# A change to a kernel

A Trainium2 kernel in raw Bass. Each change is traced through the code before it is run; then its result is given, and at the end why.

## The inputs

The reference program's inputs, by name, type and shape:

~~~text
x: float32 [3125, 16]
src: int32 [103125]
dst: int32 [103125]
edge_attr_13: float32 [103125, 13]
edge_type_8: int32 [103125]
L0_gnn_edge_emb: float32 [8, 256]
L0_gnn_w_ih: float32 [48, 16]
L0_gnn_w_hh: float32 [48, 16]
L0_gnn_b_ih: float32 [48]
L0_gnn_b_hh: float32 [48]
L1_gnn_fnet_w1: float32 [13, 32]
L1_gnn_fnet_b1: float32 [32]
L1_gnn_fnet_w2: float32 [32, 256]
L1_gnn_fnet_b2: float32 [256]
L1_gnn_gru_w_ih: float32 [48, 16]
L1_gnn_gru_w_hh: float32 [48, 16]
L1_gnn_gru_b_ih: float32 [48]
L1_gnn_gru_b_hh: float32 [48]
L2_gnn_W1: float32 [8, 16, 16]
L2_gnn_root1: float32 [16, 16]
L2_gnn_b1: float32 [16]
L2_gnn_W2: float32 [8, 16, 16]
L2_gnn_root2: float32 [16, 16]
L2_gnn_b2: float32 [16]
L3_gnn_W1: float32 [16, 64]
L3_gnn_b1: float32 [64]
L3_gnn_W2: float32 [64, 64]
L3_gnn_b2: float32 [64]
L3_gnn_W3: float32 [64, 16]
L3_gnn_b3: float32 [16]
~~~

## The kernel

This version passes the check below. Parts that the changes do not touch are left out, as marked.

~~~python
import concourse.bass as bass
from concourse import mybir
from contextlib import ExitStack
P = 128
N = 3125
E = 103125
F = 16
R = 8
A = 13
H1 = 32
H3 = 64
Q = 25
PN = N // Q
C = 24
NI = 17
J = 2 * NI * C
EP = P * J
ZROW = EP
G = 4
NG = C // G
MATVEC_GROUPS = 2
HI, LO = 98, 32
S = 9
PARTS = ((0, 9), (9, 8), (17, 8))
CX = 16
ROUND = 1.5 * 2 ** 23
KT = 102
T = 5
GRU = 4 * F
TAB = R * F
EPS = 1e-5
def build(nc, x_in, src_in, dst_in, typ_in, attr_in, w_type, w_gru0, w_net1, b_net1, w_net2, w_gru1, w_rel1,
# ... lines 33 to 35 left out
    ALU = mybir.AluOpType
    ACT = mybir.ActivationFunctionType
    X = mybir.AxisListType.X
    ctx = ExitStack()
    with ctx:
        def sb(name, shape, dt=f32):
            return ctx.enter_context(nc.sbuf_tensor(name, shape, dt))
        def sem(name):
            return ctx.enter_context(nc.semaphore(name))
        table16 = nc.dram_tensor("table16", (N, F), f32).ap()
        tableR = nc.dram_tensor("tableR", (N * R, F), f32).ap()
        table64 = nc.dram_tensor("table64", (N, H3), f32).ap()
        sums16 = nc.dram_tensor("sums16", (EP + 1, F), f32).ap()
        sums64 = nc.dram_tensor("sums64", (EP + 1, H3), f32).ap()
        counts = nc.dram_tensor("counts", (HI * LO,), f32).ap()
        keys = nc.dram_tensor("keys", (J, P), f16).ap()
        hiddens = nc.dram_tensor("hiddens", (2 * NI, 3, H1, 4, C * P // 4), bf16).ap()
        hots = nc.dram_tensor("hots", (2 * NI, P, CX * 3 * P // 2), bf16).ap()
# ... lines 54 to 56 left out
        typed = sb("typed", [P, J], i32)
        keeps = sb("keeps", [P, 2 * NI, F, 1 + C], bf16)
        norm = sb("norm", [P, J])
        slot = [sb(f"slot{h}", [P, C], i32) for h in range(2)]
        rows2 = sb("rows2", [P, 2, C * H3])
        msg2 = sb("msg2", [P, 2, H3 * (1 + C)])
        run2 = sb("run2", [P, 2, H3 * (1 + C)])
        flat2 = sb("flat2", [P, 2, C * H3])
        rows = [rows2[:, h, :].rearrange("p (j f) -> p j f", f=H3) for h in range(2)]
        msg = [msg2[:, h, :].rearrange("p (f j) -> p f j", f=H3) for h in range(2)]
        run = [run2[:, h, :].rearrange("p (f j) -> p f j", f=H3) for h in range(2)]
# ... lines 68 to 72 left out
        x3r = sb("x3r", [PN, Q, F])
        hot_src2 = sb("hot_src2", [P, 2, CX * 3 * P // 2], bf16)
        hot_src = [hot_src2[:, h, :].bitcast(f8) for h in range(2)]
        pick = sb("pick", [P, CX, S])
        rmask = sb("rmask", [P, CX, R])
        attr2 = sb("attr2", [P, 2, C * P])
        hid = [attr2[0:3 * H1 + 1, h, 0:C * P // 2].bitcast(bf16) for h in range(2)]
        prod = sb("prod", [P, G, F, F])
        relu = prod[:, 0:3, :, :].rearrange("p a b c -> p (a b c)")
        ident = sb("ident", [P, P])
        below = sb("below", [P, P])
        above = sb("above", [P, P])
        ones = sb("ones", [P, P])
        hi_i = sb("hi_i", [P, HI], bf16)
        lo_i = sb("lo_i", [P, LO], bf16)
        pn_i = sb("pn_i", [P, PN])
        q_i = sb("q_i", [P, Q])
        part_i = sb("part_i", [P, 3])
        carry_p = sb("carry_p", [P, PN])
        carry_q = sb("carry_q", [P, Q])
        by_type = attr2[:, 0, 0:12 * TAB].rearrange("p (c r f) -> p c r f", c=12, r=R)
        by_type_t = [attr2[:, 1, 512 * k:512 * (k + 1)] for k in range(2)]
        keys_b = [attr2[:, h, 2048:2048 + CX * P // 2].bitcast(f16) for h in range(2)]
        keys_t = sb("keys_t", [KT, J // KT, P], f16)
        spread = sb("spread", [P, P])
        zero_b = sb("zero_b", [P, HI], bf16)
        dhi = sb("dhi", [P, J], bf16)
        dlo = sb("dlo", [P, J], bf16)
        def part(buf, n):
            return buf[:, :, :].rearrange("p a b -> p (a b)")[:, n * J:(n + 1) * J]
        is_r, fwd, bwd = (part(rows2, n) for n in range(3))
        nkeep, mfirst, mlast = (part(run2, n) for n in range(3))
        srcf, src_p, src_t = (part(msg2, n) for n in range(3))
        keep, di = part(flat2, 0), part(flat2, 1).bitcast(i32)
        dstf = flat2[:, :, :].rearrange("p a b -> p (a b)")[:, 2 * J:3 * J + 2]
# ... lines 108 to 124 left out
        def by_slot(name, n, k=1):
            whole = sb(name, [P, k * Q * n])
            return [whole[0:PN, i * Q * n:(i + 1) * Q * n].rearrange("p (q n) -> p q n", n=n) for i in range(k)], whole
# ... lines 128 to 152 left out
        ps = ctx.enter_context(nc.psum_tensor("ps", [P, 8 * 512], f32))
        edge_w = [ps[:, 1024 * h:1024 * (h + 1)] for h in range(2)]
        hid_ps = [ps[:, 1024 * h:1024 * (h + 1)].rearrange("p (a n) -> p a n", a=2)[:, :, 0:C * P // 8]
                  for h in range(2)]
        lin_ps = ps[0:PN, 0:1536].rearrange("p (t n) -> p t n", n=256)
        tr_ps = ps[:, 2048:3072].rearrange("p (t n) -> p t n", n=128)
        carry_ps = ps[0:PN, 0:4 * 512]
        hist_ps = ps[0:HI, 3072:3072 + LO]
        misc_ps = ps[:, 3584:4096]
        turn_ps = [ps[:, 2048 + 512 * k:2560 + 512 * k] for k in range(2)]
        typed_ps = [ps[:, 3072 + 256 * k:3328 + 256 * k] for k in range(2)]
        keys_ps = ps[0:KT, 0:1024].rearrange("a (k e) -> a k e", e=P)
        def slots_ps(p, g):
            if p.gx == 4:
                return ps[:, 1024 * (g % 2):1024 * (g % 2) + 1024].rearrange("p (c n) -> p c n", c=4)[:, :, 0:S * F]
            at = 3072 + 512 * (g % 2)
            return ps[:, at:at + 3 * S * F].rearrange("p (c n) -> p c n", c=3)
        s_edges, s_x, s_weights, s_attr_w, s_zero = (sem(n) for n in
            ("s_edges", "s_x", "s_weights", "s_attr_w", "s_zero"))
        s_const = sem("s_const")
        s_dve = sem("s_dve")
        s_act = sem("s_act")
        s_act_in = sem("s_act_in")
# ... lines 176 to 183 left out
        e_scanned = sem("e_scanned")
# ... lines 185 to 191 left out
        e_picks = sem("e_picks")
        e_picked = sem("e_picked")
        e_by_type = sem("e_by_type")
        e_turned = sem("e_turned")
# ... lines 196 to 203 left out
        e_w = sem("e_w")
        e_w_used = sem("e_w_used")
# ... lines 206 to 209 left out
        NB = 2 * NI
        class Pass:
            def __init__(self, table, index, sums, width, kind, gx, groups, before, typed_w=None):
                self.table, self.index, self.sums, self.width = table, index, sums, width
                self.kind, self.gx, self.ng, self.typed_w = kind, gx, groups, typed_w
                self.cx = gx * groups
                self.cp = C - self.cx
                self.is_typed = typed_w is not None and groups > 0
                b = before
                self.number = b.number + 1 if b else 0
                self.blocks = self.number * NB
                self.steps = self.number * NI
                self.split_no = (b.split_no if b else 0) + (1 if groups else 0)
                self.got_at = b.got_at + NI * b.cp * 16 if b else 0
                self.hot_at = b.hot_at + (16 * NI if b.ng else 0) if b else 0
                self.pick_at = b.pick_at + NB * b.ng if b else 0
                self.type_at = b.type_at + (NB * b.ng if b.is_typed else 0) if b else 0
                self.net_at = b.net_at + (NB * NG if b.kind == "matvec" else 0) if b else 0
                self.attr_at = b.attr_at + (NI if b.kind == "matvec" else 0) if b else 0
        PASSES = []
        for args in ((tableR, typed, sums16, F, "plain", 4, 0, None),
                     (table16, src, sums16, F, "matvec", 3, MATVEC_GROUPS, None),
                     (table16, src, sums16, F, "matvec", 3, MATVEC_GROUPS, None),
                     (tableR, typed, sums16, F, "norm", 4, 3, 1),
                     (tableR, typed, sums16, F, "norm", 4, 3, 2),
                     (table16, src, sums16, F, "plain", 4, 4, None),
                     (table64, src, sums64, H3, "plain", 4, 0, None),
                     (table16, src, sums16, F, "plain", 4, 4, None)):
            PASSES.append(Pass(*args[:7], PASSES[-1] if PASSES else None, args[7]))
        hist_in, hist_used = sem("hist_in"), sem("hist_used")
        class Lin:
            def __init__(self, number, w, k, n):
                self.w, self.k, self.n = w, k, n
                self.at = number * T
        l_staged = sem("l_staged")
        l_turned = sem("l_turned")
# ... lines 246 to 252 left out
        def steps(eng, count, body):
            body(0, True, False)
            with eng.Fori(1, count - 1) as t:
                body(t, False, False)
            body(count - 1, False, True)
        def reused(t, n, buffers):
            return not (isinstance(t, int) and t == 0) or n >= buffers
        block = ctx.enter_context(nc.Block())
        @block.sync
        def _(sp):
# ... lines 263 to 269 left out
            for to, fro in ((wg0, w_gru0), (wn1, w_net1), (bn1, b_net1), (wn2, w_net2), (wg1, w_gru1), (wr1, w_rel1),
                            (wr2, w_rel2), (wc1, w_gcn1), (wc2, w_gcn2), (wc3, w_gcn3), (ws[1], w_rel1s), (ws[2], w_rel2s)):
                sp.dma_start(to[:, :], fro).then_inc(s_weights, 16)
            sp.dma_start(b3[:, :], b_gcn3.rearrange("(a f) -> a f", a=1).broadcast_to([PN, F])).then_inc(s_weights, 16)
            sp.wait_ge(s_const, 1)
            sp.dma_start(sums16[EP:EP + 1, :], zero[0:1, 0:F]).then_inc(s_zero, 16)
            sp.dma_start(sums64[EP:EP + 1, :], zero[0:1, :]).then_inc(s_zero, 16)
            def store_table(n, to, fro):
                sp.wait_ge(s_tab_in, n + 1)
                sp.dma_start(to.rearrange("(p q a) f -> p q (a f)", p=PN, q=Q), fro).then_inc(s_tab, 16)
            def attr_load(b, h):
                at = attr_in.rearrange("a j p -> a (j p)")
                sp.dma_start(attr[h], at[:, bass.ds(b * (C * P), C * P)]).then_inc(e_attr[h], 16)
            def hid_load(b, h):
                sp.dma_start(hid[h][0:3 * H1, :],
                             hiddens[bass.ds(b, 1), :, :, :, :].rearrange("b d i k n -> (b d i) (k n)")).then_inc(e_hid_in[h], 16)
            def turn(first):
                if not first:
                    sp.sem_inc(s_turn["sp"], 1)
            def hot_load(p, b, h):
                sp.dma_start(hot_src2[:, h, 0:p.cx * 3 * P // 2],
                             hots[bass.ds(b, 1), :, (CX - p.cx) * 3 * P // 2:].rearrange("b p n -> p (b n)")).then_inc(e_hot[h], 16)
            def keys_load(b, h):
                at = keys.rearrange("j e -> (j e)")
                fro = at[bass.ds(b * (C * P) + (C - CX) * P, CX * P)].rearrange("(a n) -> a n", a=1)
                sp.dma_start(keys_b[h], fro.broadcast_to([P, CX * P])).then_inc(k_b[h], 16)
            def edge_pass(p):
                w = p.width
                sums = p.sums[0:EP, :].rearrange("(p j) f -> p (j f)", p=P)
                if p.kind == "matvec":
                    hid_load(0, 0)
                    hid_load(1, 1)
                if p.ng:
                    hot_load(p, 0, 0)
                    hot_load(p, 1, 1)
                if p.number == 0:
                    keys_load(0, 0)
                    sp.wait_ge(s_tab, 16)
                    attr_load(0, 0)
                    attr_load(1, 1)
                def body(t, first, final):
                    for h in range(2):
                        more = not (final and h == 1)
                        if p.kind == "matvec" and not final:
                            sp.wait_ge(e_w, t * (2 * NG) + (p.net_at + (h + 1) * NG))
                            turn(first)
                            hid_load(t * 2 + (h + 2), h)
                        if p.ng and not final:
                            sp.wait_ge(e_picks, t * (2 * p.ng) + (p.pick_at + (h + 1) * p.ng))
                            turn(first)
                            hot_load(p, t * 2 + (h + 2), h)
                        if p.number == 0:
                            if more:
                                if not (first and h == 0):
                                    sp.wait_ge(k_hot, t * 2 + h)
                                    turn(first)
                                keys_load(t * 2 + (h + 1), 1 - h)
                            sp.wait_ge(k_hot, t * 2 + (h + 1))
                            sp.dma_start(hots[bass.ds(t * 2 + h, 1), :, :].rearrange("b p n -> p (b n)"),
                                         hot_src2[:, h, :]).then_inc(k_stored[h], 16)
                            if not final:
                                sp.wait_ge(e_hid_ps, t * 2 + (h + 1))
                                turn(first)
                                attr_load(t * 2 + (h + 2), h)
                            sp.wait_ge(e_hid3, t * 2 + (h + 1))
                            turn(first)
                            for k in range(4):
                                sp.dma_start(
                                    hiddens[bass.ds(t * 2 + h, 1), :, :, k, :].rearrange("b d i n -> (b i) d n"),
                                    hid3[h][k * H1:(k + 1) * H1, :, :]).then_inc(e_hid_stored[h], 16)
                        sp.wait_ge(e_flat, t * 2 + (p.blocks + h + 1))
                        sp.dma_start(sums[:, bass.ds((t * 2 + h) * (C * w), C * w)],
                                     flat[h][:, 0:C * w]).then_inc(e_stored[h], 16)
                steps(sp, NI, body)
                if p.number == 0:
                    for h in range(2):
                        sp.wait_ge(k_stored[h], 16 * NI)
                        sp.wait_ge(e_hid_stored[h], 64 * NI)
# ... lines 348 to 365 left out
        def _(pool):
# ... lines 367 to 387 left out
            for p in PASSES:
                pool.wait_ge(s_tab, 16 * (p.number + 1))
                def body(t, first, final):
                    for h in range(2):
                        pool.wait_ge(e_slots, t * 2 + (p.blocks + h + 1))
                        if not first:
                            pool.sem_inc(s_turn["pool"], 1)
                        for c in range(p.cp):
                            pool.indirect_dma_start(
                                out=rows[h][:, c, 0:p.width], out_offset=None, in_=p.table[:, :],
                                in_offset=bass.IndirectOffsetOnAxis(ap=slot[h][:, c:c + 1], axis=0)
                            ).then_inc(e_got[h], 16)
# ... lines 400 to 411 left out
        def _(act):
            done = [0]
            def activate(o, i, fn):
                done[0] += 1
                act.wait_ge(s_act_in, done[0])
                nc.scalar.activation(o, i, fn).then_inc(s_act, 1)
            def edge_pass(p):
                w = p.width
                def body(t, first, final):
                    for h in range(2):
                        if p.number == 0:
                            act.wait_ge(e_hid_ps, t * 2 + (h + 1))
                            if not (first and h == 0):
                                act.wait_ge(e_hid3, t * 2 + h)
                            nc.scalar.activation(relu.rearrange("p (a n) -> p a n", a=2), hid_ps[h], ACT.Relu,
                                                 bias=bn1[:, 0:1]).then_inc(e_hid, 1)
                        if p.is_typed:
                            for g in range(p.ng):
                                n = p.type_at + h * p.ng + g
                                act.wait_ge(e_turned, t * (2 * p.ng) + (n + 1))
                                if reused(t, n, 2):
                                    act.wait_ge(e_typed, t * (2 * p.ng) + (n - 1))
                                nc.scalar.activation(by_type_t[(h * p.ng + g) % 2], turn_ps[(h * p.ng + g) % 2],
                                                     ACT.Copy).then_inc(e_left, 1)
                        act.wait_ge(e_scanned, t * 2 + (p.blocks + h + 1))
                        if not first:
                            act.wait_ge(e_stored[h], (t + p.steps) * 16)
                        nc.scalar.activation(
                            flat[h][:, 0:C * w].rearrange("p (j f) -> p f j", f=w),
                            run[h][:, 0:w, 1:1 + C], ACT.Copy).then_inc(e_flat, 1)
                steps(act, NI, body)
            def product(l):
                def body(g, first, final):
                    act.wait_ge(l_turned, g + (l.at + 1))
                    if not first:
                        act.wait_ge(l_made, g + l.at)
                    nc.scalar.activation(lt5[0:l.k, :, :], tr_ps[0:l.k, 0:T, 0:PN], ACT.Copy).then_inc(l_left, 1)
                steps(act, T, body)
            def root():
                activate(col[:, 1, :], col[:, 0, :], ACT.Sqrt)
            def gru(l):
                product(l)
                activate(tmp[:, :, 0:2 * F], lin[:, :, 0:2 * F], ACT.Sigmoid)
                activate(y[:, :, :], tmp2[:, :, 0:F], ACT.Tanh)
# ... lines 456 to 484 left out
        def _(pe):
            pe.wait_ge(s_const, 12)
            def product(l):
                def body(g, first, final):
                    pe.wait_ge(l_staged, g + (l.at + 1))
                    if not first:
                        pe.sem_inc(s_turn["pe"], 1)
                    for k in range(T):
                        i = nc.tensor.transpose(tr_ps[0:l.k, k, 0:PN], st5[:, k, 0:l.k], ident[0:PN, 0:PN])
                    i.then_inc(l_turned, 1)
                    pe.wait_ge(l_left, g + (l.at + 1))
                    if not first:
                        pe.sem_inc(s_turn["pe"], 1)
                        pe.wait_ge(l_copied, g + l.at)
                        pe.sem_inc(s_turn["pe"], 1)
                    for k in range(T):
                        i = nc.tensor.matmul(lin_ps[:, k, 0:l.n], lt5[0:l.k, k, :], l.w[:, :],
                                             start=True, stop=True)
                    i.then_inc(l_made, 1)
                steps(pe, T, body)
            def carries(p):
                pe.wait_ge(e_last, p.number + 1)
                n = Q * p.width
                for k in range(0, n, 512):
                    m = min(512, n - k)
                    i = nc.tensor.matmul(carry_ps[:, k:k + m], carry_p[:, :], msg2[:, 0, k:k + m],
                                         start=True, stop=True)
                i.then_inc(e_carried, 1)
            def turn(first):
                if not first:
                    pe.sem_inc(s_turn["pe"], 1)
            def histogram_pass(p):
                nc.tensor.matmul(hist_ps, zero_b[:, :], zero_b[:, 0:LO], start=True, stop=False)
                def body(t, first, final):
                    for h in range(2):
                        pe.wait_ge(e_attr[h], t * 16 + 16)
                        turn(first)
                        if not first:
                            pe.wait_ge(e_hid, t * 2 + (h - 1))
                            turn(first)
                        n = C * P // 8
                        for k in range(4):
                            for m in range(2):
                                at = (2 * k + m) * n
                                i = nc.tensor.matmul(hid_ps[h][k * H1:(k + 1) * H1, m, :], wn1[:, :],
                                                     attr[h][:, at:at + n], start=True, stop=True)
                        i.then_inc(e_hid_ps, 1)
                        pe.wait_ge(hist_in, t * 2 + (h + 1))
                        if not first:
                            pe.sem_inc(s_turn["pe"], 1)
                        for c in range(C):
                            i = nc.tensor.matmul(hist_ps, hot_hi[h][:, c, :], hot_lo[h][:, c, :],
                                                 start=False, stop=False)
                        i.then_inc(hist_used, 1)
                steps(pe, NI, body)
                nc.tensor.matmul(hist_ps, zero_b[:, :], zero_b[:, 0:LO], start=False, stop=True).then_inc(s_hist, 1)
            def picks(p, t, h, g, first):
                n = h * p.ng + g
                if g == 0:
                    pe.wait_ge(e_hot[h], t * 16 + (p.hot_at + 16))
                    turn(first)
                if reused(t, p.pick_at + n, 2):
                    pe.wait_ge(e_picked, t * (2 * p.ng) + (p.pick_at + n - 1))
                    turn(first)
                o = slots_ps(p, n)
                for c in range(p.gx):
                    k = 0
                    for j, (q0, qn) in enumerate(PARTS):
                        at = ((g * p.gx + c) * 3 + j) * P
                        for d in range(3):
                            i = nc.tensor.matmul(o[:, c, 0:qn * F], hot_src[h][0:PN, at:at + P],
                                                 x3[:, d, q0:q0 + qn, :].rearrange("p q f -> p (q f)"),
                                                 start=(k == 0), stop=(k == 8), skip_group_check=True)
                            k += 1
                i.then_inc(e_picks, 1)
            def pick_pass(p):
                pe.wait_ge(e_x3, p.split_no)
                for g in range(p.ng):
                    picks(p, 0, 0, g, True)
                def next_picks(t, h, g, first, final):
                    if h == 0:
                        picks(p, t, 1, g, first)
                    elif not final:
                        picks(p, t + 1, 0, g, first)
                def typed_part(t, h, g, first):
                    n = h * p.ng + g
                    pe.wait_ge(e_by_type, t * (2 * p.ng) + (p.type_at + n + 1))
                    turn(first)
                    if reused(t, p.type_at + n, 2):
                        pe.wait_ge(e_left, t * (2 * p.ng) + (p.type_at + n - 1))
                        turn(first)
                    for c in range(p.gx):
                        i = nc.tensor.transpose(turn_ps[n % 2][:, c * P:(c + 1) * P],
                                                by_type[:, g * p.gx + c, :, :].rearrange("p r f -> p (r f)"), ident[:, :])
                    i.then_inc(e_turned, 1)
                def typed_product(t, h, g, first):
                    n = h * p.ng + g
                    pe.wait_ge(e_left, t * (2 * p.ng) + (p.type_at + n + 1))
                    turn(first)
                    for c in range(p.gx):
                        k = (g * p.gx + c) * F
                        i = nc.tensor.matmul(typed_ps[h][:, k:k + F], by_type_t[n % 2][:, c * P:(c + 1) * P],
                                             ws[p.typed_w][:, :], start=True, stop=True)
                    i.then_inc(e_typed, 1)
                def edge_matrices(t, h, g, first):
# ... lines 590 to 593 left out
                    if reused(t, n, 2):
                        pe.wait_ge(e_w_used, t * (2 * NG) + (n - 1))
                        turn(first)
                    for c in range(G):
                        at = (g * G + c) * P
                        for d in range(3):
                            i = nc.tensor.matmul(edge_w[g % 2][:, c * F * F:(c + 1) * F * F], hid[h][:, at:at + P],
                                                 wn23[:, d, :], start=(d == 0), stop=(d == 2), skip_group_check=True)
                    i.then_inc(e_w, 1)
                def body(t, first, final):
                    for h in range(2):
                        if p.kind == "matvec":
                            for g in range(NG):
                                if g % 2 == 0 and g // 2 < p.ng:
                                    next_picks(t, h, g // 2, first, final)
                                edge_matrices(t, h, g, first)
                        else:
                            for g in range(p.ng):
                                next_picks(t, h, g, first, final)
                                if p.is_typed:
                                    typed_part(t, h, g, first)
                                    if g:
                                        typed_product(t, h, g - 1, first)
                            if p.is_typed:
                                typed_product(t, h, p.ng - 1, first)
# ... lines 619 to 660 left out
        def _(dve):
            chain = {"n": 0, "t": None, "per": 0}
            def link(i):
                i.then_inc(s_dve, 1)
                chain["n"] += 1
                v = chain["n"]
                if chain["t"] is not None:
                    v = chain["t"] * chain["per"] + (v - chain["per"])
                dve.wait_ge(s_dve, v)
            def chained_steps(count, body):
                at = chain["n"]
                body(0, True, False)
                per = chain["n"] - at
                with dve.Fori(1, count - 1) as t:
                    chain["t"], chain["per"] = t, per
                    body(t, False, False)
                assert chain["n"] == at + 2 * per
                chain["t"] = None
                chain["n"] = at + (count - 1) * per
                body(count - 1, False, True)
            V = nc.vector
            asked = [0]
            def activated():
                asked[0] += 1
                dve.wait_ge(s_act, asked[0])
            def product(l, bias=True):
                def body(g, first, final):
                    if not first:
                        dve.wait_ge(l_turned, g + l.at)
                    V.tensor_scalar(st5[:, :, 0:l.k], state[:, bass.ds(g * T, T), 0:l.k], 1.0, None,
                                    ALU.mult).then_inc(l_staged, 1)
                    dve.wait_ge(l_made, g + (l.at + 1))
                    V.tensor_scalar(lin[:, bass.ds(g * T, T), 0:l.n], lin_ps[:, 0:T, 0:l.n], 1.0, None,
                                    ALU.mult).then_inc(l_copied, 1)
                steps(dve, T, body)
                dve.wait_ge(l_copied, l.at + T)
            def fill_slot(p, b, h):
                V.tensor_scalar(slot[h][:, :], p.index[:, bass.ds(b * C, C)], 0, None,
                                ALU.add).then_inc(e_slots, 1)
            def masks(p, b):
                at = b * C + p.cp
                if p.is_typed:
                    V.tensor_tensor(rmask[:, 0:p.cx, :], typ[:, bass.ds(at, p.cx)].unsqueeze(2).broadcast_to([P, p.cx, R]),
                                    q_i[:, 0:R].unsqueeze(1).broadcast_to([P, p.cx, R]), ALU.is_equal)
                link(V.tensor_tensor(pick[:, 0:p.cx, :], slot_of[:, bass.ds(at, p.cx)].unsqueeze(2).broadcast_to([P, p.cx, S]),
                                     q_i[:, 0:S].unsqueeze(1).broadcast_to([P, p.cx, S]), ALU.is_equal))
            def pick_rows(p, t, h, g):
                n = h * p.ng + g
                c0 = g * p.gx
                m = prod[:, :, :, :].rearrange("p c o i -> p (c o i)")[:, 0:p.gx * S * F].rearrange(
                    "p (c q f) -> p c q f", c=p.gx, q=S)
                dve.wait_ge(e_picks, t * (2 * p.ng) + (p.pick_at + n + 1))
                link(V.tensor_tensor(m, slots_ps(p, n).rearrange("p c (q f) -> p c q f", q=S),
                                     pick[:, c0:c0 + p.gx, :].unsqueeze(3).broadcast_to([P, p.gx, S, F]), ALU.mult))
                V.tensor_reduce(rows[h][:, p.cp + c0:p.cp + c0 + p.gx, 0:F], m.rearrange("p c q f -> p c f q"),
                                X, ALU.add).then_inc(e_picked, 1)
                dve.wait_ge(e_picked, t * (2 * p.ng) + (p.pick_at + n + 1))
                if p.is_typed:
                    if reused(t, p.type_at + n, p.ng):
                        dve.wait_ge(e_turned, t * (2 * p.ng) + (p.type_at + n + 1 - p.ng))
                    V.tensor_tensor(by_type[:, c0:c0 + p.gx, :, :],
                                    rows[h][:, p.cp + c0:p.cp + c0 + p.gx, 0:F].unsqueeze(2).broadcast_to([P, p.gx, R, F]),
                                    rmask[:, c0:c0 + p.gx, :].unsqueeze(3).broadcast_to([P, p.gx, R, F]),
                                    ALU.mult).then_inc(e_by_type, 1)
                    if g == p.ng - 1:
                        dve.wait_ge(e_by_type, t * (2 * p.ng) + (p.type_at + n + 1))
            def edge_pass(p, extra=None):
                w = p.width
                link(V.memset(run[1][:, 0:w, C:C + 1], 0.0))
                fill_slot(p, 0, 0)
                fill_slot(p, 1, 1)
                if p.ng:
                    masks(p, 0)
                    for g in range(p.ng):
                        pick_rows(p, 0, 0, g)
                def body(t, first, final):
                    for h in range(2):
                        nt, nh = (t, 1) if h == 0 else (t + 1, 0)
                        more = p.ng and not (final and h == 1)
                        if extra:
                            extra(t, h, first, final)
                        if more:
                            masks(p, t * 2 + (h + 1))
                            if p.kind != "matvec":
                                for g in range(p.ng):
                                    pick_rows(p, nt, nh, g)
                        m = msg[h]
                        if p.cp:
                            dve.wait_ge(e_got[h], t * (16 * p.cp) + (p.got_at + 16 * p.cp))
                        cols = C
                        if p.is_typed:
                            cols = p.cp
                            dve.wait_ge(e_typed, t * (2 * p.ng) + (p.type_at + (h + 1) * p.ng))
                            V.tensor_tensor(
                                m[:, 0:F, 1 + p.cp:1 + C],
                                typed_ps[h][:, 0:p.cx * F].rearrange("p (j f) -> p f j", f=F),
                                norm[:, bass.ds((t * 2 + h) * C + p.cp, p.cx)].unsqueeze(1).broadcast_to([P, F, p.cx]),
                                ALU.mult)
                        if p.kind == "plain":
                            link(V.tensor_copy(m[:, 0:w, 1:1 + cols],
                                               rows[h][:, 0:cols, 0:w].rearrange("p j f -> p f j")))
                        elif p.kind == "norm":
                            link(V.tensor_tensor(
                                m[:, 0:w, 1:1 + cols], rows[h][:, 0:cols, 0:w].rearrange("p j f -> p f j"),
                                norm[:, bass.ds((t * 2 + h) * C, cols)].unsqueeze(1).broadcast_to([P, w, cols]), ALU.mult))
                        else:
                            for g in range(NG):
                                if more and g % 2 == 0 and g // 2 < p.ng:
                                    pick_rows(p, nt, nh, g // 2)
                                n = p.net_at + h * NG + g + 1
                                dve.wait_ge(e_w, t * (2 * NG) + n)
                                link(V.tensor_tensor(
                                    prod[:, :, :, :],
                                    edge_w[g % 2].rearrange("p (c o i) -> p c o i", c=G, o=F),
                                    rows[h][:, g * G:(g + 1) * G, 0:F].unsqueeze(2).broadcast_to([P, G, F, F]),
                                    ALU.mult))
                                V.tensor_reduce(
                                    m[:, 0:F, 1 + g * G:1 + (g + 1) * G].rearrange("p f j -> p j f"),
                                    prod[:, :, :, :], X, ALU.add).then_inc(e_w_used, 1)
                                dve.wait_ge(e_w_used, t * (2 * NG) + n)
                        if not final:
                            fill_slot(p, t * 2 + (h + 2), h)
                        link(V.tensor_copy(m[:, 0:w, 0:1], run[1 - h][:, 0:w, C:C + 1]))
                        if not first:
                            dve.wait_ge(e_flat, t * 2 + (p.blocks + h - 1))
                        for k in range(w // F):
                            i = V.tensor_tensor_scan(
                                run[h][:, k * F:(k + 1) * F, :].rearrange("p f j -> p (f j)"),
                                keeps[:, bass.ds(t * 2 + h, 1), :, :].rearrange("p b f j -> p (b f j)"),
                                m[:, k * F:(k + 1) * F, :].rearrange("p f j -> p (f j)"), 0.0, ALU.mult, ALU.add)
                            if k + 1 < w // F:
                                link(i)
                        i.then_inc(e_scanned, 1)
                        dve.wait_ge(e_scanned, t * 2 + (p.blocks + h + 1))
                chained_steps(NI, body)
                V.tensor_tensor(msg2[:, 0, 0:Q * w].rearrange("p (q f) -> p q f", f=w),
                                run[1][:, 0:w, C].unsqueeze(1).broadcast_to([P, Q, w]),
                                carry_q[:, :].unsqueeze(2).broadcast_to([P, Q, w]), ALU.mult).then_inc(e_last, 1)
            def split(v):
                left = v
                for d in range(3):
                    link(V.tensor_copy(x3[:, d, :, :], left))
                    if d < 2:
                        link(V.tensor_tensor(x3r[:, :, :], left, x3[:, d, :, :], ALU.subtract))
                        left = x3r[:, :, :]
                dve.sem_inc(e_x3, 1)
            def div_mod(v, p_, q_):
                link(V.tensor_scalar(p_, v, float(-(Q // 2)), 1.0 / Q, ALU.add, ALU.mult))
                link(V.tensor_scalar(p_, p_, ROUND, None, ALU.add))
                link(V.tensor_scalar(p_, p_, -ROUND, None, ALU.add))
                link(V.scalar_tensor_tensor(q_, p_, -float(Q), v, ALU.mult, ALU.add))
            def node_sums(p, o):
                w = p.width
                dve.wait_ge(e_ends, 16 * Q * (p.number + 1))
                dve.wait_ge(e_carried, p.number + 1)
                link(V.tensor_tensor(o, ends[:, :, 0:w],
                                     carry_ps[:, 0:Q * w].rearrange("p (q f) -> p q f", f=w), ALU.add))
            def per_node(a, w):
                return a.unsqueeze(2).broadcast_to([PN, Q, w])
            def inverse_root():
                dve.sem_inc(s_act_in, 1)
                activated()
                link(V.reciprocal(col[:, 2, :], col[:, 1, :]))
                link(V.tensor_tensor(col[:, 2, :], col[:, 2, :], col[:, 0, :], ALU.mult))
                link(V.tensor_tensor(col[:, 2, :], col[:, 2, :], col[:, 1, :], ALU.add))
                link(V.tensor_scalar(col[:, 2, :], col[:, 2, :], 0.5, None, ALU.mult))
                link(V.reciprocal(col[:, 1, :], col[:, 2, :]))
            def layer_norm(o, i):
                link(V.tensor_reduce(col[:, 0, :], i, X, ALU.add))
                link(V.tensor_scalar(col[:, 0, :], col[:, 0, :], 1.0 / F, None, ALU.mult))
                link(V.tensor_tensor(tmp[:, :, 0:F], i, per_node(col[:, 0, :], F), ALU.subtract))
                link(V.tensor_tensor(tmp2[:, :, 0:F], tmp[:, :, 0:F], tmp[:, :, 0:F], ALU.mult))
                link(V.tensor_reduce(col[:, 0, :], tmp2[:, :, 0:F], X, ALU.add))
                link(V.tensor_scalar(col[:, 0, :], col[:, 0, :], 1.0 / F, EPS, ALU.mult, ALU.add))
                inverse_root()
                link(V.tensor_tensor(o, tmp[:, :, 0:F], per_node(col[:, 1, :], F), ALU.mult))
# ... lines 837 to 908 left out
            link(V.reciprocal(norm[:, :], norm[:, :]))
            def hot_rows(t, h, first, final):
                if not first:
                    dve.wait_ge(hist_used, t * 2 + (h - 1))
# ... lines 913 to 917 left out
                V.tensor_tensor(hot_lo[h][:, :, :],
                                dlo[:, bass.ds((t * 2 + h) * C, C)].unsqueeze(2).broadcast_to([P, C, LO]),
                                lo_i[:, :].unsqueeze(1).broadcast_to([P, C, LO]), ALU.is_equal).then_inc(hist_in, 1)
                for j in range(3):
                    i = V.tensor_scalar(hot_src[h].rearrange("p (c j e) -> p c j e", c=CX, j=3)[:, :, j, :],
# ... lines 923 to 1026 left out
def kernel(**inputs):
# ... lines 1028 to 1033 left out
    def gru_weights(w_ih, w_hh, b_ih, b_hh):
        w = np.zeros((2 * F + 2, GRU), np.float32)
        w[0:F, 0:3 * F] = w_ih.T
        w[F:2 * F, 0:2 * F] = w_hh.T[:, 0:2 * F]
        w[F:2 * F, 3 * F:] = w_hh.T[:, 2 * F:]
        w[2 * F, 0:3 * F] = b_ih
        w[2 * F + 1, 0:2 * F] = b_hh[0:2 * F]
        w[2 * F + 1, 3 * F:] = b_hh[2 * F:]
        return w
    def rel_weights(w, root, bias):
        o = np.zeros((F + 1, TAB + F), np.float32)
        o[0:F, 0:TAB] = w.transpose(1, 0, 2).reshape(F, TAB)
        o[0:F, TAB:] = root
        o[F, TAB:] = bias
        return o
    def by_out(w):
        return w.reshape(-1, F, F).transpose(0, 2, 1).reshape(-1, F * F)
# ... lines 1051 to 1074 left out
    args = [nc.dram_tensor(k, v.shape, mybir.dt.from_np(v.dtype), kind="ExternalInput").ap() for k, v in arrays.items()]
    out = nc.dram_tensor("out_0", (N, F), mybir.dt.float32, kind="ExternalOutput").ap()
    build(nc, *args, out)
    return run(nc, [arrays], core_ids=[0]).results[0]["out_0"]
~~~

## The check

Each version is built for the chip and then run in the instruction-level simulator with its race detector on. The run must end, and the outputs must be finite and agree with the reference within bounds. A version can fail by a data race, a semaphore race, a deadlock, NaN or inf, wrong values, a read of memory that it has not written, or a refusal by the build. The simulator fills memory that was never written with NaN and refuses most reads of bytes that still belong to an earlier tile.

## Change 1, to the kernel above

~~~diff
--- before.py
+++ after.py
@@ -78,6 +78,8 @@
         attr2 = sb("attr2", [P, 2, C * P])
         hid = [attr2[0:3 * H1 + 1, h, 0:C * P // 2].bitcast(bf16) for h in range(2)]
         prod = sb("prod", [P, G, F, F])
+        prods = [prod[:, :, :, :].rearrange("p a b c -> p (a b c)")] + [
+            msg2[:, h, F * (1 + C):F * (1 + C) + G * F * F] for h in range(2)]
         relu = prod[:, 0:3, :, :].rearrange("p a b c -> p (a b c)")
         ident = sb("ident", [P, P])
         below = sb("below", [P, P])
@@ -90,7 +92,7 @@
         part_i = sb("part_i", [P, 3])
         carry_p = sb("carry_p", [P, PN])
         carry_q = sb("carry_q", [P, Q])
-        by_type = attr2[:, 0, 0:12 * TAB].rearrange("p (c r f) -> p c r f", c=12, r=R)
+        by_type = attr2[:, 0, 0:CX * TAB].rearrange("p (c r f) -> p c r f", c=CX, r=R)
         by_type_t = [attr2[:, 1, 512 * k:512 * (k + 1)] for k in range(2)]
         keys_b = [attr2[:, h, 2048:2048 + CX * P // 2].bitcast(f16) for h in range(2)]
         keys_t = sb("keys_t", [KT, J // KT, P], f16)
@@ -164,9 +166,10 @@
         keys_ps = ps[0:KT, 0:1024].rearrange("a (k e) -> a k e", e=P)
         def slots_ps(p, g):
             if p.gx == 4:
-                return ps[:, 1024 * (g % 2):1024 * (g % 2) + 1024].rearrange("p (c n) -> p c n", c=4)[:, :, 0:S * F]
-            at = 3072 + 512 * (g % 2)
-            return ps[:, at:at + 3 * S * F].rearrange("p (c n) -> p c n", c=3)
+                at = 1024 * (g % p.buffers)
+                return ps[:, at:at + 1024].rearrange("p (c n) -> p c n", c=4)[:, :, 0:S * F]
+            bank = (0, 1, 2, 3, 7)[g % 5] if p.is_typed else 4 + g % 4
+            return ps[:, 512 * bank:512 * bank + 3 * S * F].rearrange("p (c n) -> p c n", c=3)
         s_edges, s_x, s_weights, s_attr_w, s_zero = (sem(n) for n in
             ("s_edges", "s_x", "s_weights", "s_attr_w", "s_zero"))
         s_const = sem("s_const")
@@ -215,6 +218,8 @@
                 self.cx = gx * groups
                 self.cp = C - self.cx
                 self.is_typed = typed_w is not None and groups > 0
+                self.buffers = 5 if self.is_typed else 4
+                assert 2 * groups % self.buffers == 0
                 b = before
                 self.number = b.number + 1 if b else 0
                 self.blocks = self.number * NB
@@ -230,8 +235,8 @@
         for args in ((tableR, typed, sums16, F, "plain", 4, 0, None),
                      (table16, src, sums16, F, "matvec", 3, MATVEC_GROUPS, None),
                      (table16, src, sums16, F, "matvec", 3, MATVEC_GROUPS, None),
-                     (tableR, typed, sums16, F, "norm", 4, 3, 1),
-                     (tableR, typed, sums16, F, "norm", 4, 3, 2),
+                     (tableR, typed, sums16, F, "norm", 3, 5, 1),
+                     (tableR, typed, sums16, F, "norm", 3, 5, 2),
                      (table16, src, sums16, F, "plain", 4, 4, None),
                      (table64, src, sums64, H3, "plain", 4, 0, None),
                      (table16, src, sums16, F, "plain", 4, 4, None)):
@@ -310,14 +315,14 @@
                 def body(t, first, final):
                     for h in range(2):
                         more = not (final and h == 1)
+                        if p.ng and not final:
+                            sp.wait_ge(e_picks, t * (2 * p.ng) + (p.pick_at + (h + 1) * p.ng))
+                            turn(first)
+                            hot_load(p, t * 2 + (h + 2), h)
                         if p.kind == "matvec" and not final:
                             sp.wait_ge(e_w, t * (2 * NG) + (p.net_at + (h + 1) * NG))
                             turn(first)
                             hid_load(t * 2 + (h + 2), h)
-                        if p.ng and not final:
-                            sp.wait_ge(e_picks, t * (2 * p.ng) + (p.pick_at + (h + 1) * p.ng))
-                            turn(first)
-                            hot_load(p, t * 2 + (h + 2), h)
                         if p.number == 0:
                             if more:
                                 if not (first and h == 0):
@@ -543,8 +548,8 @@
                 if g == 0:
                     pe.wait_ge(e_hot[h], t * 16 + (p.hot_at + 16))
                     turn(first)
-                if reused(t, p.pick_at + n, 2):
-                    pe.wait_ge(e_picked, t * (2 * p.ng) + (p.pick_at + n - 1))
+                if reused(t, n, p.buffers):
+                    pe.wait_ge(e_picked, t * (2 * p.ng) + (p.pick_at + n + 1 - p.buffers))
                     turn(first)
                 o = slots_ps(p, n)
                 for c in range(p.gx):
@@ -667,6 +672,15 @@
                 if chain["t"] is not None:
                     v = chain["t"] * chain["per"] + (v - chain["per"])
                 dve.wait_ge(s_dve, v)
+            def mark(i):
+                i.then_inc(s_dve, 1)
+                chain["n"] += 1
+                v = chain["n"]
+                if chain["t"] is not None:
+                    v = chain["t"] * chain["per"] + (v - chain["per"])
+                return v
+            def after(v):
+                dve.wait_ge(s_dve, v)
             def chained_steps(count, body):
                 at = chain["n"]
                 body(0, True, False)
@@ -680,6 +694,7 @@
                 body(count - 1, False, True)
             V = nc.vector
             asked = [0]
+            sums_of = {}
             def activated():
                 asked[0] += 1
                 dve.wait_ge(s_act, asked[0])
@@ -704,26 +719,59 @@
                                     q_i[:, 0:R].unsqueeze(1).broadcast_to([P, p.cx, R]), ALU.is_equal)
                 link(V.tensor_tensor(pick[:, 0:p.cx, :], slot_of[:, bass.ds(at, p.cx)].unsqueeze(2).broadcast_to([P, p.cx, S]),
                                      q_i[:, 0:S].unsqueeze(1).broadcast_to([P, p.cx, S]), ALU.is_equal))
-            def pick_rows(p, t, h, g):
+            def products(p, u):
+                if u >= 3:
+                    after(sums_of[u - 3])
+                return prods[u % 3]
+            def pick_mult(p, t, h, g, u):
                 n = h * p.ng + g
                 c0 = g * p.gx
-                m = prod[:, :, :, :].rearrange("p c o i -> p (c o i)")[:, 0:p.gx * S * F].rearrange(
-                    "p (c q f) -> p c q f", c=p.gx, q=S)
+                o = products(p, u)[:, 0:p.gx * S * F].rearrange("p (c q f) -> p c q f", c=p.gx, q=S)
                 dve.wait_ge(e_picks, t * (2 * p.ng) + (p.pick_at + n + 1))
-                link(V.tensor_tensor(m, slots_ps(p, n).rearrange("p c (q f) -> p c q f", q=S),
-                                     pick[:, c0:c0 + p.gx, :].unsqueeze(3).broadcast_to([P, p.gx, S, F]), ALU.mult))
-                V.tensor_reduce(rows[h][:, p.cp + c0:p.cp + c0 + p.gx, 0:F], m.rearrange("p c q f -> p c f q"),
-                                X, ALU.add).then_inc(e_picked, 1)
+                V.tensor_tensor(o, slots_ps(p, n).rearrange("p c (q f) -> p c q f", q=S),
+                                pick[:, c0:c0 + p.gx, :].unsqueeze(3).broadcast_to([P, p.gx, S, F]),
+                                ALU.mult).then_inc(e_picked, 1)
+            def pick_sum(p, t, h, g, u):
+                n = h * p.ng + g
+                c0 = p.cp + g * p.gx
                 dve.wait_ge(e_picked, t * (2 * p.ng) + (p.pick_at + n + 1))
+                sums_of[u] = mark(V.tensor_reduce(
+                    rows[h][:, c0:c0 + p.gx, 0:F],
+                    prods[u % 3][:, 0:p.gx * S * F].rearrange("p (c q f) -> p c f q", c=p.gx, q=S), X, ALU.add))
+            def spread_types(p, t, h, g, u):
+                n = h * p.ng + g
+                c0 = g * p.gx
+                if reused(t, n, p.ng):
+                    dve.wait_ge(e_turned, t * (2 * p.ng) + (p.type_at + n + 1 - p.ng))
+                after(sums_of[u])
+                V.tensor_tensor(by_type[:, c0:c0 + p.gx, :, :],
+                                rows[h][:, p.cp + c0:p.cp + c0 + p.gx, 0:F].unsqueeze(2).broadcast_to([P, p.gx, R, F]),
+                                rmask[:, c0:c0 + p.gx, :].unsqueeze(3).broadcast_to([P, p.gx, R, F]),
+                                ALU.mult).then_inc(e_by_type, 1)
+            def pick_block(p, t, h):
+                for g in range(p.ng):
+                    pick_mult(p, t, h, g, g)
+                    if g >= 1:
+                        pick_sum(p, t, h, g - 1, g - 1)
+                    if p.is_typed and g >= 2:
+                        spread_types(p, t, h, g - 2, g - 2)
+                pick_sum(p, t, h, p.ng - 1, p.ng - 1)
                 if p.is_typed:
-                    if reused(t, p.type_at + n, p.ng):
-                        dve.wait_ge(e_turned, t * (2 * p.ng) + (p.type_at + n + 1 - p.ng))
-                    V.tensor_tensor(by_type[:, c0:c0 + p.gx, :, :],
-                                    rows[h][:, p.cp + c0:p.cp + c0 + p.gx, 0:F].unsqueeze(2).broadcast_to([P, p.gx, R, F]),
-                                    rmask[:, c0:c0 + p.gx, :].unsqueeze(3).broadcast_to([P, p.gx, R, F]),
-                                    ALU.mult).then_inc(e_by_type, 1)
-                    if g == p.ng - 1:
-                        dve.wait_ge(e_by_type, t * (2 * p.ng) + (p.type_at + n + 1))
+                    spread_types(p, t, h, p.ng - 2, p.ng - 2)
+                    spread_types(p, t, h, p.ng - 1, p.ng - 1)
+                    dve.wait_ge(e_by_type, t * (2 * p.ng) + (p.type_at + (h + 1) * p.ng))
+            def net_mult(p, t, h, g, u):
+                n = p.net_at + h * NG + g + 1
+                o = products(p, u).rearrange("p (c o i) -> p c o i", c=G, o=F)
+                dve.wait_ge(e_w, t * (2 * NG) + n)
+                V.tensor_tensor(o, edge_w[g % 2].rearrange("p (c o i) -> p c o i", c=G, o=F),
+                                rows[h][:, g * G:(g + 1) * G, 0:F].unsqueeze(2).broadcast_to([P, G, F, F]),
+                                ALU.mult).then_inc(e_w_used, 1)
+            def net_sum(p, t, h, g, u):
+                dve.wait_ge(e_w_used, t * (2 * NG) + (p.net_at + h * NG + g + 1))
+                sums_of[u] = mark(V.tensor_reduce(
+                    msg[h][:, 0:F, 1 + g * G:1 + (g + 1) * G].rearrange("p f j -> p j f"),
+                    prods[u % 3].rearrange("p (c o i) -> p c o i", c=G, o=F), X, ALU.add))
             def edge_pass(p, extra=None):
                 w = p.width
                 link(V.memset(run[1][:, 0:w, C:C + 1], 0.0))
@@ -731,8 +779,7 @@
                 fill_slot(p, 1, 1)
                 if p.ng:
                     masks(p, 0)
-                    for g in range(p.ng):
-                        pick_rows(p, 0, 0, g)
+                    pick_block(p, 0, 0)
                 def body(t, first, final):
                     for h in range(2):
                         nt, nh = (t, 1) if h == 0 else (t + 1, 0)
@@ -742,9 +789,11 @@
                         if more:
                             masks(p, t * 2 + (h + 1))
                             if p.kind != "matvec":
-                                for g in range(p.ng):
-                                    pick_rows(p, nt, nh, g)
+                                pick_block(p, nt, nh)
                         m = msg[h]
+                        if not (first and h == 0):
+                            dve.wait_ge(e_scanned, t * 2 + (p.blocks + h))
+                        mark(V.tensor_copy(m[:, 0:w, 0:1], run[1 - h][:, 0:w, C:C + 1]))
                         if p.cp:
                             dve.wait_ge(e_got[h], t * (16 * p.cp) + (p.got_at + 16 * p.cp))
                         cols = C
@@ -764,23 +813,25 @@
                                 m[:, 0:w, 1:1 + cols], rows[h][:, 0:cols, 0:w].rearrange("p j f -> p f j"),
                                 norm[:, bass.ds((t * 2 + h) * C, cols)].unsqueeze(1).broadcast_to([P, w, cols]), ALU.mult))
                         else:
+                            u = 0
                             for g in range(NG):
-                                if more and g % 2 == 0 and g // 2 < p.ng:
-                                    pick_rows(p, nt, nh, g // 2)
-                                n = p.net_at + h * NG + g + 1
-                                dve.wait_ge(e_w, t * (2 * NG) + n)
-                                link(V.tensor_tensor(
-                                    prod[:, :, :, :],
-                                    edge_w[g % 2].rearrange("p (c o i) -> p c o i", c=G, o=F),
-                                    rows[h][:, g * G:(g + 1) * G, 0:F].unsqueeze(2).broadcast_to([P, G, F, F]),
-                                    ALU.mult))
-                                V.tensor_reduce(
-                                    m[:, 0:F, 1 + g * G:1 + (g + 1) * G].rearrange("p f j -> p j f"),
-                                    prod[:, :, :, :], X, ALU.add).then_inc(e_w_used, 1)
-                                dve.wait_ge(e_w_used, t * (2 * NG) + n)
+                                picks = more and g // 2 < p.ng
+                                net_mult(p, t, h, g, u)
+                                if g:
+                                    if picks and g % 2 == 1:
+                                        pick_sum(p, nt, nh, g // 2, u - 1)
+                                    else:
+                                        net_sum(p, t, h, g - 1, u - 1)
+                                u += 1
+                                if picks and g % 2 == 0:
+                                    pick_mult(p, nt, nh, g // 2, u)
+                                    net_sum(p, t, h, g, u - 1)
+                                    u += 1
+                            net_sum(p, t, h, NG - 1, u - 1)
                         if not final:
                             fill_slot(p, t * 2 + (h + 2), h)
-                        link(V.tensor_copy(m[:, 0:w, 0:1], run[1 - h][:, 0:w, C:C + 1]))
+                        if p.kind == "matvec":
+                            after(sums_of[u - 1])
                         if not first:
                             dve.wait_ge(e_flat, t * 2 + (p.blocks + h - 1))
                         for k in range(w // F):
@@ -791,8 +842,8 @@
                             if k + 1 < w // F:
                                 link(i)
                         i.then_inc(e_scanned, 1)
-                        dve.wait_ge(e_scanned, t * 2 + (p.blocks + h + 1))
                 chained_steps(NI, body)
+                dve.wait_ge(e_scanned, p.blocks + NB)
                 V.tensor_tensor(msg2[:, 0, 0:Q * w].rearrange("p (q f) -> p q f", f=w),
                                 run[1][:, 0:w, C].unsqueeze(1).broadcast_to([P, Q, w]),
                                 carry_q[:, :].unsqueeze(2).broadcast_to([P, Q, w]), ALU.mult).then_inc(e_last, 1)
~~~

### Trace

1. The diff, in order.
- `prods`: `prod` plus two views of `msg2`, columns 400 to 1423 of each half.
- `by_type`: 12 to 16 columns of 128 in `attr2[:, 0]`.
- `slots_ps`: four buffers for gx 4 (banks 0-7), banks 4-7 for matvec, banks 0, 1, 2, 3, 7 for typed.
- `Pass`: `buffers` and an assert.
- `PASSES`: the typed passes go from 4 x 3 to 3 x 5.
- SP: `hot_load` moves ahead of `hid_load`.
- `picks`: reuse distance `p.buffers`, with no wait in a pass's first uses.
- DVE: `mark`, `after`, `sums_of`; `pick_rows` is split into `pick_mult`, `pick_sum`, `spread_types`; `net_mult` and `net_sum` are added.
- The column-0 copy into `m` moves early; the `e_scanned` wait moves to the next half and to the pass end.

2. `prods`. A half of `msg2` has 64*25 = 1600 columns; 400+1024 = 1424 fits. At width 16, `m[:, 0:F]` uses columns 0 to 399, and `e_last` writes 0:400. The width-64 pass has no groups, so it touches no `prods`. After it, `node_sums` waits `e_carried`, so PE has read `msg2` before pass 7 writes there. `src_p` and the other setup views live before pass 0, which calls no `products`. Disjoint.

3. Assert: 0, 4%4, 10%5 and 8%4 are all 0. `by_type` is 16*128 = 2048 of 3072 columns, and a typed pass uses 15. `rmask` and `pick` hold 16. `cp` becomes 9, and `hot_load` offset is 192, size 2880: total 3072, the tensor's width.

4. Does `picks` overwrite an unread PSUM buffer? Typed, n=5: the wait is `pick_at + 5 + 1 - 5`, the mult of n=0, which used bank 0 as n=5 does. A middle trip takes `10t + pick_at + n - 4`; the last trip has t an integer other than 0, so it waits too. Matvec n=0 at t: `4t + pick_at - 3`, the n=0 use of t-1. `e_picked` now fires at the mult, the only PSUM reader. The unwaited first uses follow `pe.wait_ge(e_x3, p.split_no)`, which comes from DVE after the earlier pass's sums. Held.

5. `e_w_used` fires at the mult, also the last reader of `edge_w`. Matvec u sequence with picks: net0 u0, pick0 u1, net1 u2, net2 u3 (after sum 0), pick1 u4 (after sum 1), net3 u5 (after sum 2), net4 u6, net5 u7. At g=1 `pick_sum` takes u-1 = 1; at g=2 `net_sum` takes group 1 with u 2; at g=3 `pick_sum` takes 4; the last `net_sum` takes 7. Each matches its mult. Without picks u equals g.

6. Do u below 3 overwrite products still being reduced from the previous block? `after(sums_of[u - 1])` closes a matvec half, and the `link` in `masks` waits the whole count before the next picks. In the loop a mark is `t * per + n - per`, and every use reads a mark made in the same body, so no stale trip value is used. First and middle bodies make equal marks, satisfying the assert.

7. `e_scanned`: half h waits `2t + blocks + h`, which is all earlier scans, before it reads `run[1 - h]`. The skipped first half reads the linked memset. `dve.wait_ge(e_scanned, p.blocks + NB)` precedes `e_last`. The early copy into column 0 is covered by the later `link`, or by `after` in matvec, before the scan. `fill_slot` follows all `e_w_used` waits, so Pool cannot refill `rows[h]` early.

8. Deadlock in a typed pass? PE in block b issues picks of b+1 group g, needing only block b's mult, then `typed_part(b, g)`, needing `e_by_type` of b, finished earlier. DVE's spread for b+1 waits `e_turned` of (b, g). ACT's copies of b wait on flat(b-1), whose scan is issued before. SP's reordered waits name picks issued before that block's edge matrices, which a line left out in part does not contradict. No cycle appears. `turn_ps` alternates by n%2, and 10 uses per trip keep parity.

9. `typed_ps`: 15*16 = 240 of 256, in bank 6, apart from pick banks 0-3 and 7 and turn banks 4, 5. Reusing `by_type` in pass 4 follows the `e_typed` waits of pass 3, and PE issues the products after the transposes.

10. Does every reader sized for four groups fit three? PE writes `for c in range(p.gx)` into `turn_ps[n % 2][:, c * P:(c + 1) * P]`: now columns 0 to 383. ACT is unchanged: `nc.scalar.activation(by_type_t[...], turn_ps[...], ACT.Copy)` takes the full 512 columns of `turn_ps`, ps 2048:2560 or 2560:3072. So columns 384 to 511 are read though no typed transpose writes them.

11. Who wrote them earlier? In bank 4 and bank 5, matvec picks of passes 1 and 2 write 3*144 = 432 columns on 128 partitions, so 384 to 431 hold data. For 432 to 511: `product` writes `tr_ps[0:l.k, k, 0:PN]`; k=3 reaches bank-4 columns 384 to 508 but only on partitions below `l.k`, and k=4 reaches bank-5 columns 0 to 124. `lin_ps`, `carry_ps`, `edge_w`, `hid_ps` and `keys_ps` stay in banks 0-3; `hist_ps` and `misc_ps` are banks 6 and 7. The gx-4 picks that use banks 4 and 5 come only in passes 5 and 7, and reach 400 columns (256+144) of each.

12. Thus bank-5 columns 432 to 511, and columns 509 to 511 of bank 4 on every partition, have no printed writer before pass 3. A left-out setup section of PE might use these banks; it is not guessed at. `typed_product` reads only `by_type_t` columns 0 to 383, so the values would not reach the output, but the read itself takes unwritten PSUM filled with NaN. The Trainium skill's PSUM page says a matmul clears bits, not data, over its bank, so transposing into the same bank gives these columns no values.

13. Weighing: the orderings hold on the printed lines. The one certain fault is ACT's first typed copy in pass 3, at g=0 or g=1, reading columns that three transposes leave unwritten. It would occur on every schedule. The expected first failure is a read of never-written memory; the remaining doubt is an unseen setup write to banks 4 and 5.

Verdict before the run: it reads memory that it has not written, or goes out of bounds (chance of passing: 22 in 100).

### Result

The version read memory that it had not written, or went out of bounds.

~~~text
RuntimeError: Attempt to read data for psum tensor ps (id: 1) accessed memory that's partially uninitialized
~~~

## Trying a fix

Steps 10 to 12 found this: the message's psum tensor `ps` is what ACT reads through `turn_ps`, 512 columns for 384 transposed ones. The message names no columns. The repair bounds source and destination by `p.gx * P`; `typed_product` reads no further.

~~~diff
--- before.py
+++ after.py
@@ -437,5 +437,6 @@
                                 if reused(t, n, 2):
                                     act.wait_ge(e_typed, t * (2 * p.ng) + (n - 1))
-                                nc.scalar.activation(by_type_t[(h * p.ng + g) % 2], turn_ps[(h * p.ng + g) % 2],
+                                nc.scalar.activation(by_type_t[(h * p.ng + g) % 2][:, 0:p.gx * P],
+                                                     turn_ps[(h * p.ng + g) % 2][:, 0:p.gx * P],
                                                      ACT.Copy).then_inc(e_left, 1)
                         act.wait_ge(e_scanned, t * 2 + (p.blocks + h + 1))
~~~

Three transposes write columns 0 to 383 before `e_turned`, and ACT now reads exactly those; the matmuls read exactly what ACT writes. No semaphore count or space total changes. The first run stopped early, so later orderings in passes 3 to 7 are untested: the split DVE chains, the five pick buffers and left-out users of banks 4 to 7. The printed waits cover each traced reuse, so a pass is the likelier outcome. Chance of passing: 83 in 100.

The patched version passed the check.

The patched version passes, so bounding ACT's typed copy removes the refused read, and the orderings the forecast called untested held in the simulator; it was not run on a chip. The patch cures the fault: source and destination shrink to the 384 columns that the transposes write and `typed_product` reads. It adds no wait and gives up no part of the change. No other printed place shows the same slip.

## Why change 1 failed

An ACT copy may read only what was written before it, so its slice has to stay within the bytes that earlier writes have filled. This rule on unwritten memory comes from the check. Before the change `gx` was 4 in the typed passes, so the transposes filled 4 x 128 = 512 columns and the whole-bank copy was exact. On a chip the stale columns would land in `by_type_t` columns 384 to 511, which `typed_product` never reads, so by the code only the checker objects (not run).

The trace in hindsight. Steps 10 to 12 decided it. Step 8's "needing only block b's mult" leaves out the wait on `e_hot[h]` that `picks` makes at g=0, which adds no cycle. The result settles the doubt in steps 12 and 13: no left-out setup writes those bytes fully. Step 13's "at g=0 or g=1" stays open, since the message names no instruction; on the printed lines bank 4 already fails at g=0. Left-out lines carried step 2 (where the setup views are read), step 4 (where `split` is called) and step 8 (`edge_matrices`). Step 8's finding of no deadlock is borne out only by the patched version, which keeps those waits.

To carry over. When a change narrows what one engine writes into a buffer, check that each reader's slice still lies within what has been written, by this writer or an earlier one; here the simulator refused ACT's read of an unwritten tail even though no later product uses it.
